# A change to a kernel

A Trainium2 kernel in raw Bass. Each change is traced through the code before it is run; then its result is given, and at the end why.

## The inputs

From the reference program:

~~~python
kernel_name = 'mk_flamingo_gated_d2_seqx_r8_0d72a5'
~~~

The reference program's inputs, by name, type and shape:

~~~text
x: float32 [4, 256, 256]
ctx_1024: float32 [4, 256, 128]
g_xattn: float32 [2]
g_ffn: float32 [2]
L0_xattn_in_proj_w: float32 [256, 128]
L0_xattn_conv_w: float32 [256, 4]
L0_xattn_conv_b: float32 [256]
L0_xattn_x_proj_w: float32 [40, 256]
L0_xattn_dt_proj_w: float32 [256, 8]
L0_xattn_dt_proj_b: float32 [256]
L0_xattn_A_log: float32 [256, 16]
L0_xattn_D: float32 [256]
L0_ffn_w1: float32 [1024, 256]
L0_ffn_w2: float32 [256, 1024]
L1_xattn_Wq: float32 [256, 2048]
L1_xattn_Wk: float32 [128, 2048]
L1_xattn_Wv: float32 [128, 2048]
L1_xattn_Wo: float32 [2048, 256]
L1_xattn_gq: float32 [128]
L1_xattn_gk: float32 [128]
L1_ffn_gate_weight: float32 [8, 256]
L1_ffn_w_gate: float32 [8, 176, 256]
L1_ffn_w_up: float32 [8, 176, 256]
L1_ffn_w_down: float32 [8, 256, 176]
L1_ffn_sw_gate: float32 [352, 256]
L1_ffn_sw_up: float32 [352, 256]
L1_ffn_sw_down: float32 [256, 352]
~~~

## The kernel

This version passes the check below. Parts that the changes do not touch are left out, as marked.

~~~python
from contextlib import ExitStack
import numpy as np
import concourse.bass as bass
from concourse import mybir
F32 = mybir.dt.float32
F32R = mybir.dt.float32r
BF16 = mybir.dt.bfloat16
U32 = mybir.dt.uint32
ALU = mybir.AluOpType
ACT = mybir.ActivationFunctionType
AX = mybir.AxisListType
P = 128
B, S, DM = 4, 256, 256
DC = 128
T = B * S
NT = T // P
DI, NS, TAPS, DR = 256, 16, 4, 8
PAD = 4
CH = P // NS
ST = DI // CH
# ... lines 21 to 37 left out
AT = {
    "piece": -0.12, "piece_T": 2.18, "piece_pow": 0.835,
    "scores": 6.1, "head_max": 6.1, "probs_T": 8.21, "values": 9.81, "project_out": 10.31,
    "f_stat": 2.29, "f_norm": 2.79, "f_quant": 3.26, "f_xqT": 4.35, "f_up": 5.35, "f_square": 6.13, "f_peak": 7.14, "f_scale": 7.8, "f_scale2": 8.55, "f_round": 9.19,
    "f_hT": 9.53, "f_down": 10.2, "second": 2.94, "a_stat": 14.22, "a_xn": 15.22, "a_lnT": 16.53,
# ... lines 43 to 45 left out
    "m_stat": 10.53, "m_xn": 11.7, "m_T": 11.91, "m_route": 12.73, "m_pick": 13.31, "m_weight": 13.75, "m_spread": 14.49, "m_cwT": 15.97,
# ... lines 47 to 50 left out
END = 16 * B + 10.2
def plan():
    def at(base, k, *names):
        return [(base + AT[name], name, k) for name in names]
    for k in range(16 * B):
        if k < 2:
            yield AT["keys0"] + k, "piece", k
        else:
            yield from at(k, k, "piece")
        yield from at(k, k, "piece_T", "piece_pow", "scores", "head_max", "probs_T", "values", "project_out")
    for b in range(B):
        t, x0 = (0, "0") if b == 0 else (16 * (b - 1), "")
        for name in ("f_stat", "f_norm", "f_quant", "f_xqT", "a_stat", "a_xn", "a_lnT"):
            yield t + AT[name + x0], name, b
        for a in range(2):
            for name in ("f_up", "f_square", "f_peak", "f_scale", "f_scale2", "f_round", "f_hT", "f_down"):
                yield t + AT[name + x0] + AT["second" + x0] * a, name, 2 * b + a
        t = 16 * b + 15
        if b < B - 1:
            yield from at(t, b, "m_stat", "m_xn", "m_T", "m_route", "m_pick", "m_weight", "m_spread", "m_cwT")
    for name in ("m_stat", "m_xn", "m_T", "m_route", "m_pick", "m_weight", "m_spread", "m_cwT"):
        yield END + AT[name + "3"], name, B - 1
    for g in range(4):
        yield AT["G0"] + g, "G", g
    for b in range(B):
        yield AT["f_stat0"] + (-.1, .1, .8, .9)[b], "x1", b
    for n in range(5):
        yield AT["w_low0"] + .8 * n, "w_low", n
    yield END - 2, "w_split", 0
    yield END - 1.8, "w_split", 1
    yield END + .6, "w_split", 2
    yield END - 1.5, "x_split", 0
    yield END + AT["x_split1"], "x_split", 1
    for m, (ft, c) in enumerate(ORDER):
        yield from at(END + m, m, "gate", "up", "cw", "down")
        if c == 1 and ft + FIRST < FT:
            yield from at(END + m, ft + FIRST, "w_split")
# ... lines 88 to 94 stand in the diff
}
def in_order(engine, mine):
    after = AFTER.get(engine, {})
    for _, name, k in sorted(((t + after.get(name, 0), name, k) for t, name, k in plan() if name in mine), key=lambda e: e[0]):
        mine[name](k)
def build(nc, d):
    with ExitStack() as ctx:
        def sb(name, shape, dt=F32):
            return ctx.enter_context(nc.sbuf_tensor(name, shape, dt))
        def sem(name):
            return ctx.enter_context(nc.semaphore(name))
        ps = ctx.enter_context(nc.psum_tensor("ps", [P, 8, 512], F32))
        x = sb("x", [P, NT, DM])
        ctxn = sb("ctxn", [P, NT, DC])
        ctxH = sb("ctxH", [P, B, PAD + S], F32R)
        ctxL = sb("ctxL", [P, B, PAD + S], F32R)
        inT = sb("inT", [P, DI])
        cstage = sb("cstage", [P, 2048])
        u = sb("u", [P, 2, T])
        xp = sb("xp", [P, 2, 2 * P + DR])
        bcz = sb("bcz", [P, 4096])
        rA = sb("rA", [P, 8192], F32R)
        rK = sb("rK", [P, 4096], F32R)
        sel = sb("sel", [P, 8, P], F32R)
        nwin = sb("nwin", [P, 2 * P - CH])
        work = sb("work", [P, 9216])
# ... lines 121 to 126 stand in the diff
        ones = sb("ones", [P, P])
        acol = sb("acol", [P, ST])
        nacol = sb("nacol", [P, ST])
        dtw = sb("dtw", [DR, DI])
        ec = sb("ec", [P, 2, 3])
        gates = sb("gates", [P, 4])
        tg = sb("tg", [P, 4])
        gqk = sb("gqk", [P, 2])
        gkq = sb("gkq", [P, 1])
        st6 = sb("st6", [P, NT, 6])
        mv = sb("mv", [P, NT, 2])
        ve = sb("ve", [P, NT])
        rstd = sb("rstd", [P, NT])
        nb8 = sb("nb8", [P, NT])
# ... lines 141 to 143 left out
        q8 = sb("q8", [P, 10, NT])
# ... lines 145 to 155 left out
        rti = sb("rti", [P, NT, E], U32)
# ... lines 157 to 161 left out
        sz = bcz[:, 2 * T:4 * T].rearrange("p (i l) -> p i l", i=NT)
        XD = rA[:, 0:4096].rearrange("p (s t) -> p s t", s=4)
        XU = rA[:, 4096:8192].rearrange("p (s t) -> p s t", s=4)
        ctxTr = work[:, 0:T]
        selr = work[:, T:2 * T].rearrange("p (j m) -> p j m", j=8)
        dab = [work[:, 2048:3072], cstage[:, 0:1024]]
        dex = [work[:, 3072:4096], cstage[:, 1024:2048]]
        dlt = [work[:, 4096:5120], stage[:, 4096:5120]]
        dre = [work[:, 5120:6144], stage[:, 5120:6144]]
        dtl = work[0:DR, 8192:9216]
        dA = [work[:, i * T:(i + 1) * T] for i in (0, 1)]
        dBu = [work[:, i * T:(i + 1) * T] for i in (2, 3)]
        hb = [work[:, i * T:(i + 1) * T] for i in (4, 5)]
        hC = [work[:, i * T:(i + 1) * T] for i in (6, 7, 8)]
# ... lines 176 to 182 left out
        xl = uf[:, 0:512].rearrange("p (i c) -> p i c", i=2)
        xq = uf[:, 512:768].bitcast(BF16).rearrange("p (i c) -> p i c", i=2)
        xqT = uf[:, 768:1024].bitcast(BF16).rearrange("p (k t) -> p k t", k=2)
        w1q = w12q[:, 0, :].rearrange("p (k f) -> p k f", k=2)
        w2q = w12q[:, 1, :].rearrange("p (k o) -> p k o", k=FT0)
        Wqr = stage[:, 0:4096]
        Wkr = cstage[:, 0:2048]
        WqH = rA[:, 0:4096].rearrange("p (k n) -> p k n", k=2)
        WqL = rA[:, 4096:8192].rearrange("p (k n) -> p k n", k=2)
        WkH, WkL = rK[:, 0:2048], rK[:, 2048:4096]
        WvT = stage[:, 4096:6144].rearrange("p (h c) -> p h c", c=DC)
        kT = stage[:, 0:3072].rearrange("p (g h t) -> p g h t", g=RING, h=GRP)
        qT = stage[:, 3072:6144].rearrange("p (g h t) -> p g h t", g=RING, h=GRP)
# ... lines 196 to 202 stand in the diff
        xmL = rA[:, 2048:4096].rearrange("p (k t) -> p k t", k=2)
        wr = [bcz[:, 768 * i:768 * i + 768] for i in range(4)]
        wH = [rA[:, 4096:4864], rA[:, 5632:6400], rA[:, 7168:7936]]
        wL = [rA[:, 4864:5632], rA[:, 6400:7168], sel[:, :, :].rearrange("p j m -> p (j m)")[:, 0:768]]
        hH = [rK[:, 1024 * i:1024 * i + 512] for i in range(3)]
        hL = [rK[:, 1024 * i + 512:1024 * i + 1024] for i in range(3)]
        sg = [work[:, 512 * i:512 * i + 512] for i in range(2)]
        hm = [work[:, 1024 + 512 * i:1536 + 512 * i] for i in range(2)]
        yo = [work[:, 2048 + 512 * i:2560 + 512 * i].rearrange("p (i c) -> p i c", i=2) for i in range(4)]
        xm = work[:, 7936:8448].rearrange("p (i c) -> p i c", i=2)
        cwHL = work[:, 8448:8576].rearrange("p (i m) -> p i m", i=2)
        rt = work[:, 8576:8960].rearrange("p (i a e) -> p i a e", i=NT, a=6)
        xmf = cstage[:, :].rearrange("p (k t) -> p k t", k=2)
        cwTf = uf[0:64, 1024:2048]
        esel = xT[0:64].rearrange("p a b k t -> p (a b k t)")[:, 0:FTR * P]
        cwT = rK[0:64, 3072:4096]
        s = {}
        for name in ("ld_ctxT ld_wc ld_x ld_sel ld_xp ld_small ld_w ld_ctxn ld_wq ld_wk ld_wo ld_wv ld_moe0 ld_moe1 ld_moe2 "
                     "ld_moe3 ld_esel ld_out dve_chain "
                     "pool_init ctx_split conv_w sel_ready conv_done u_done zstat zpow znb sz_done xproj_done "
                     "dtl_evac bc_evac dpre_done dabs drelu dexp done_1p dln ddelta dhi_done dlo_done "
# ... lines 224 to 232 stand in the diff
        block = ctx.enter_context(nc.Block())
        @block.sync
        def _(sp):
            sp.dma_start(inT[:, :], d["inT"]).then_inc(s["ld_wc"], 16)
            sp.dma_start(cstage[:, 0:1024], d["cw"].partition_broadcast(P)).then_inc(s["ld_wc"], 16)
            sp.dma_start(ctxTr, d["ctxT"]).then_inc(s["ld_ctxT"], 16)
            sp.dma_start(ec[:, :, :], d["ec"]).then_inc(s["ld_small"], 16)
            sp.dma_start(gates[:, :], d["gates"].partition_broadcast(P)).then_inc(s["ld_small"], 16)
            sp.dma_start(x[:, :, :], d["x"].rearrange("b (h p) c -> p (b h) c", p=P)).then_inc(s["ld_x"], 16)
            sp.dma_start(xp[:, :, :], d["xp"]).then_inc(s["ld_xp"], 16)
            sp.dma_start(dtw[:, :], d["dtw"]).then_inc(s["ld_small"], 16)
            sp.dma_start(acol[:, :], d["acol"]).then_inc(s["ld_small"], 16)
            sp.dma_start(gqk[:, :], d["gqk"]).then_inc(s["ld_small"], 16)
            sp.dma_start(selr, d["sel"]).then_inc(s["ld_sel"], 16)
# ... lines 247 to 250 left out
            sp.dma_start(ctxn[:, :, :], d["ctx"].rearrange("b (h p) c -> p (b h) c", p=P)).then_inc(s["ld_ctxn"], 16)
            sp.dma_start(gw[:, :, :], d["gw"]).then_inc(s["ld_ctxn"], 16)
            sp.dma_start(iota8[:, :], d["iota8"]).then_inc(s["ld_ctxn"], 16)
            sp.dma_start(G[:, :, :].rearrange("p h o -> p (h o)"), d["Wo"]).then_inc(s["ld_wo"], 16)
# ... lines 255 to 258 left out
            sp.wait_ge(s["yT_done"], 2 * B)
            sp.dma_start(stage[:, 4096:6144], d["WvT"]).then_inc(s["ld_wv"], 16)
            sp.wait_ge(s["x2_done"], NT)
# ... lines 262 to 265 left out
            for b in range(B):
                sp.wait_ge(s["out_done"], 2 * b + 2)
                sp.dma_start(d["out"][b].rearrange("(h p) c -> p h c", p=P), yo[b]).then_inc(s["ld_out"], 16)
            sp.wait_ge(s["ld_out"], 16 * B)
# ... lines 270 to 273 left out
        def three(pe, out, pairs):
            terms = [(a, r) for aH, aL, rH, rL in pairs for a, r in ((aH, rH), (aH, rL), (aL, rH))]
            for n, (a, r) in enumerate(terms):
                last = pe.matmul(out, a, r, start=(n == 0), stop=(n == len(terms) - 1))
            return last
        @block.tensor
        def _(pe):
# ... lines 281 to 283 left out
            for et in range(2):
                for hf in range(2):
                    w_ = slice(et * P, et * P + P)
                    for z, (aw, r) in enumerate(((wcH, ctxH), (wcH, ctxL), (wcL, ctxH))):
# ... lines 288 to 291 left out
                        for j in range(TAPS):
                            c0 = PAD - (TAPS - 1) + j
                            last = pe.matmul(ps[:, 2 * et + hf, :], aw[:, j, w_], r[:, 2 * hf:2 * hf + 2, c0:c0 + S],
# ... lines 295 to 320 left out
            def nsum(t):
# ... lines 322 to 325 left out
                for hf in range(2):
                    if t == ST - 1:
# ... lines 328 to 330 left out
                    if t == ST - 1 or hf == 1:
                        last.then_inc(s["nsum_done"], 1)
            pe.wait_ge(s["sel_ready"], 1)
            for t in range(ST):
# ... lines 335 to 339 left out
                for hf in range(2):
                    last = pe.matmul(ps[:, hf, :], sel[:, j, :], XD[:, g, 512 * hf:512 * hf + 512], start=True, stop=True)
# ... lines 342 to 346 left out
                for hf in range(2):
                    last = pe.matmul(ps[:, 2 + 2 * (t % 2) + hf, :], sel[:, j, :], XU[:, g, 512 * hf:512 * hf + 512],
                                     start=True, stop=True)
                last.then_inc(s["ubc_done"], 1)
                if t >= NSUM_LAG:
                    nsum(t - NSUM_LAG)
            for t in range(ST - NSUM_LAG, ST):
                nsum(t)
            pe.wait_ge(s["exp_done"], ST)
            pe.wait_ge(s["dbu_done"], ST)
            pe.wait_ge(s["yg_done"], 1)
            for et in range(2):
                for b in range(B):
                    if et == 1:
                        pe.wait_ge(s["yg_done"], b + 2)
                    for lh in range(2):
                        last = pe.transpose(ps[:, b, lh * DM + et * P:lh * DM + et * P + P],
                                            yg[:, et, b * S + lh * P:b * S + lh * P + P], ident[:, :])
# ... lines 365 to 369 left out
            def f_xqT(b):
                pe.wait_ge(s["fq"], b + 1)
                take(7, "fqT_evac", b + 1)
                for k in range(2):
                    for i in range(2):
                        last = pe.transpose(ps[:, 7, :].bitcast(BF16)[:, k * S + i * P:k * S + i * P + P],
                                            xq[:, i, k * P:k * P + P], identb[:, :])
                last.then_inc(s["fqT_done"], 1)
            def f_up(i):
# ... lines 379 to 392 left out
            def f_down(i):
                pe.wait_ge(s["fT_evac"], i + 1)
                take(6, "x2_done", i + 1)
# ... lines 396 to 398 left out
            def value_out(g):
                if g == 0:
                    pe.wait_ge(s["ld_wo"], 16)
                    pe.wait_ge(s["ld_wv"], 16)
                    pe.wait_ge(s["x1_done"], B)
                for n in (2 * g, 2 * g + 1):
                    if n >= 2:
                        pe.wait_ge(s["G_evac"], n - 1)
                    for a in range(2):
                        last = pe.matmul(ps[:, 4 + n % 2, a * DM:(a + 1) * DM], WvT[:, 2 * n + a, :], G[:, 2 * n + a, :],
                                         start=True, stop=True)
                    last.then_inc(s["G_done"], 1)
            def a_lnT(b):
                pe.wait_ge(s["axn"], 2 * b + 2)
                take(7, "axTL", b + 1)
                for k in range(2):
                    for i in range(2):
                        last = pe.transpose(ps[:, 7, k * S + i * P:k * S + i * P + P], xn[:, i, k * P:k * P + P], ident[:, :])
                last.then_inc(s["axT_done"], 1)
            def piece(p):
# ... lines 419 to 423 left out
                if kind < 2:
                    if p == 0:
                        pe.wait_ge(s["wk_split"], 2)
                    a_ = slice(PAD + tt * P, PAD + tt * P + P)
                    pairs = [(ctxH[:, b, a_], ctxL[:, b, a_], WkH[:, n_], WkL[:, n_])]
                else:
                    pe.wait_ge(s["axTH"], b + 1)
                    pe.wait_ge(s["axTL"], b + 1)
                    pe.wait_ge(s["wqh"], 4)
                    pe.wait_ge(s["wql"], 4)
                    a_ = slice(tt * P, tt * P + P)
                    pairs = [(xT[:, b % 2, 0, k, a_], xT[:, b % 2, 1, k, a_], WqH[:, k, n_], WqL[:, k, n_]) for k in range(2)]
                three(pe, ps[:, 6, :], pairs).then_inc(s["piece_done"], 1)
            def piece_T(p):
# ... lines 438 to 442 left out
                for a in range(GRP):
                    last = pe.transpose(ps[:, 7, a * P:a * P + P], praw[p % 4][:, a * P:a * P + P], ident[:, :])
                last.then_inc(s["pT_done"], 1)
            def scores(n):
                G_, a = divmod(n, GRP)
                if a == 0:
                    pe.wait_ge(s["pT_evac"], 4 * G_ + 4)
                if n >= 2:
                    pe.wait_ge(s["exps"], 2 * (n - 1))
                for qt in range(2):
                    last = pe.matmul(ps[:, n % 2, qt * S:qt * S + S], qT[:, G_ % RING, a, qt * P:qt * P + P],
                                     kT[:, G_ % RING, a, :], start=True, stop=True)
                last.then_inc(s["sc_done"], 1)
# ... lines 456 to 462 stand in the diff
                                            Pb[n % 4][:, qt, kt * P:kt * P + P], ident[:, :])
                last.then_inc(s["PT_done"], 1)
            def values(n):
# ... lines 466 to 478 stand in the diff
                if h == 0 and b >= 1:
                    pe.wait_ge(s["x3_done"], b)
                for qt in range(2):
                    last = pe.matmul(ps[:, 5, qt * DM:qt * DM + DM], Us[n % 3][:, qt * P:qt * P + P], G[:, h, :],
                                     start=(h == 0 and qt == 0), stop=(h == H - 1), skip_group_check=True)
                last.then_inc(s["y_done"], 1)
            def m_T(b):
                pe.wait_ge(s["mxn"], 2 * b + 2)
                take(7, "mxT_evac", b + 1)
                for k in range(2):
                    for i in range(2):
                        last = pe.transpose(ps[:, 7, k * S + i * P:k * S + i * P + P], xm[:, i, k * P:k * P + P], ident[:, :])
                last.then_inc(s["mxT_done"], 1)
            def m_route(b):
# ... lines 493 to 505 left out
            def product(m, which, bank):
# ... lines 507 to 509 left out
                return three(pe, ps[0:rows, bank, :],
# ... lines 511 to 513 left out
            def gate(m):
                ft, c = ORDER[m]
                if m == 0:
                    pe.wait_ge(s["U_evac"], 16 * B)
                    pe.wait_ge(s["x3_done"], B)
                    pe.wait_ge(s["raw_done"], 16 * B)
# ... lines 520 to 528 left out
                if m >= 1:
                    pe.wait_ge(s["m1_done"], m)
                product(m, 1, 5).then_inc(s["up_mm"], 1)
            def cw(m):
                ft, c = ORDER[m]
                t_ = slice(c * 512, c * 512 + 512)
                if ft < FTR:
                    pe.wait_ge(s["cwc"], c + 1)
                    if m >= 1:
                        pe.wait_ge(s["m2_done"], m)
                    pe.matmul(ps[:, 6, :], esel[:, ft * P:ft * P + P], cwT[:, t_], start=True, stop=True).then_inc(s["cw_mm"], 1)
            def down(m):
                ft, c = ORDER[m]
                rows = min(P, FALL - ft * P)
# ... lines 543 to 549 stand in the diff
                    terms = ((hH[m % 3], wH[ft % FIRST]), (hH[m % 3], wL[ft % FIRST]), (hL[m % 3], wH[ft % FIRST]))
                    for z, (a, w) in enumerate(terms):
                        last = pe.matmul(ps[:, i // 2, (i % 2) * DM:(i % 2) * DM + DM], a[0:rows, a_], w[0:rows, 512:768],
                                         start=(ft == 0 and z == 0 and i % 2 == 0), stop=(ft == FT - 1 and z == 2),
                                         skip_group_check=True)
                last.then_inc(s["down_done"], 1)
            mine = dict(piece=piece, scores=scores, piece_T=piece_T, probs_T=probs_T, project_out=project_out, values=values,
                        f_xqT=f_xqT, f_up=f_up, f_hT=f_hT, f_down=f_down, G=value_out, a_lnT=a_lnT, m_T=m_T, m_route=m_route,
                        m_cwT=m_cwT, gate=gate, up=up, cw=cw, down=down)
            in_order("pe", mine)
        @block.scalar
        def _(act):
            act.wait_ge(s["ld_ctxT"], 16)
            act.copy(ctxH[:, :, PAD:], ctxTr.rearrange("p (b l) -> p b l", b=B)).then_inc(s["ctx_split"], 1)
# ... lines 564 to 566 left out
            act.copy(identb[:, :], ident[:, :]).then_inc(s["gate_done"], 1)
# ... lines 568 to 578 left out
            act.copy(dtl, ps[0:DR, 0:2, :].rearrange("p a n -> p (a n)")).then_inc(s["dtl_evac"], 1)
# ... lines 580 to 598 left out
            def soft_hi(part):
# ... lines 600 to 603 left out
                act.copy(XD[r_, 2 * et + half, c_], dlt[et][r_, c_]).then_inc(s["dhi_done"], 1)
                act.wait_ge(s["ddelta"], 2 * c + 2)
                act.copy(XU[r_, 2 * et + half, c_], dab[et][r_, c_]).then_inc(s["dhi_done"], 1)
# ... lines 607 to 612 left out
            act.copy(Bs, ps[:, 6:8, :].rearrange("p a n -> p (a n)")).then_inc(s["bc_evac"], 1)
# ... lines 614 to 616 left out
            act.copy(Cs, ps[:, 6:8, :].rearrange("p a n -> p (a n)")).then_inc(s["bc_evac"], 1)
# ... lines 618 to 620 left out
            for t in range(ST):
# ... lines 622 to 624 left out
                act.activation(dA[t % 2].rearrange("p (b l) -> p b l", b=B)[:, :, 1:S],
                               ps[:, 0:2, :].rearrange("p a (b l) -> p (a b) l", b=2)[:, :, 1:S], ACT.Exp,
# ... lines 627 to 639 left out
            def f_up(i):
# ... lines 641 to 644 left out
                    act.wait_ge(s["mm1_done"], 2 * i + n + 1)
                    act.activation(g1[:, 512 * n:512 * n + 512], ps[:, 6 + n, :], ACT.Gelu, scale=q8[:, 6, i:i + 1]
                                   ).then_inc(s["g1_done"], 1)
                act.wait_ge(s["g1_done"], 2 * i + 2)
                if i >= 2:
                    act.wait_ge(s["fhq"], i - 1)
                act.activation(g2[i % 2], g1, ACT.Gelu).then_inc(s["fact"], 1)
            def f_square(i):
                act.wait_ge(s["fact"], 2 * i + 1)
                act.activation(g1, g2[i % 2], ACT.Square, accum_out=q8[:, 7, i:i + 1]).then_inc(s["fact"], 1)
            def value_out(g):
                for n in (2 * g, 2 * g + 1):
                    act.wait_ge(s["G_done"], n + 1)
# ... lines 658 to 665 stand in the diff
            def a_lnT(b):
                act.wait_ge(s["axT_done"], b + 1)
                if b >= 2:
                    act.wait_ge(s["piece_done"], 16 * (b - 1))
                act.copy(xT[:, b % 2, 0, :, :].rearrange("p k t -> p (k t)"), ps[:, 7, :]).then_inc(s["axTH"], 1)
            def piece(p):
                act.wait_ge(s["piece_done"], p + 1)
                if p >= 4:
                    act.wait_ge(s["pT_done"], p - 3)
                    act.wait_ge(s["psq_done"], p - 3)
                act.copy(praw[p % 4], ps[:, 6, :]).then_inc(s["raw_done"], 1)
            def softmax(n):
                act.wait_ge(s["hmax"], 2 * n + 2)
                if n >= 4:
                    act.wait_ge(s["PT_done"], n - 3)
                for qt in range(2):
                    act.activation(Pb[n % 4][:, qt, :], ps[:, n % 2, qt * S:qt * S + S], ACT.Exp,
                                   bias=hs[:, n % 4, 2 + qt:3 + qt], scale=rq[:, (n // GRP) % RING, n % GRP, qt:qt + 1],
                                   accum_out=hs[:, n % 4, 4 + qt:5 + qt]).then_inc(s["exps"], 1)
            def PT_half(n):
# ... lines 686 to 692 stand in the diff
                    act.activation(rt[:, i, 0, :], ps[:, 7, i * E:i * E + E], ACT.Exp, bias=rt[:, i, 4, 0:1],
                                   accum_out=rt[:, i, 4, 1:2]).then_inc(s["rexp"], 1)
            def x_split(c):
                act.wait_ge(s["mxT_evac"], 2 * c + 2)
                act.wait_ge(s["piece_done"], 16 * B)
                for k in range(2):
                    act.copy(xmH[:, k, c * 512:c * 512 + 512], xmf[:, k, c * 512:c * 512 + 512]).then_inc(s["xmh"], 1)
            def w_split(ft):
                act.wait_ge(s[f"ld_moe{ft % 4}"], 16 * (ft // 4 + 1))
                act.wait_ge(s["piece_done"], 16 * B)
                if ft >= FIRST:
                    act.wait_ge(s["down_done"], ORDER.index((ft - FIRST, 1)) + 1)
                act.copy(wH[ft % FIRST], wr[ft % 4]).then_inc(s["wsplit"], 1)
            def silu(m):
                rows = min(P, FALL - ORDER[m][0] * P)
                act.wait_ge(s["gate_mm"], m + 1)
                if m == 0:
                    act.wait_ge(s["pT_done"], 16 * B)
                    act.wait_ge(s["psq_done"], 16 * B)
# ... lines 712 to 714 left out
            def hidden_hi(m):
# ... lines 716 to 722 left out
                act.copy(hH[m % 3][0:rows, :], hm[m % 2][0:rows, :]).then_inc(s["hH_done"], 1)
            mine = dict(piece=piece, scores=softmax, probs_T=PT_half, f_stat=f_stat, f_up=f_up, f_square=f_square, G=value_out, a_lnT=a_lnT,
                        m_route=m_route, x_split=x_split, w_split=w_split, gate=silu, cw=hidden_hi)
            in_order("act", mine)
        @block.vector
        def _(dve):
# ... lines 729 to 738 left out
            dve.tensor_tensor(ctxL[:, :, PAD:], ctxTr.rearrange("p (b l) -> p b l", b=B), ctxH[:, :, PAD:].bitcast(F32), ALU.subtract
                              ).then_inc(s["ctx_split"], 1)
            dve.wait_ge(s["conv_w"], 2)
            dve.tensor_tensor(wcL, wc, wcH.bitcast(F32), ALU.subtract).then_inc(s["conv_w"], 1)
# ... lines 743 to 753 left out
            stats(range(NT), "zstat", 0)
# ... lines 755 to 757 left out
            dve.tensor_copy(sel[:, :, :], selr).then_inc(s["sel_ready"], 1)
# ... lines 759 to 775 left out
            def soft_1p(c):
                et, c_ = SOFT[c]
                dve.wait_ge(s["done_1p"], c + 1)
                link(dve.scalar_tensor_tensor(dex[et][:, c_], dab[et][:, c_], 1.0, dex[et][:, c_], ALU.subtract, ALU.subtract))
                dve.wait_ge(s["drelu"], c + 1)
                link(dve.tensor_tensor(dex[et][:, c_], dre[et][:, c_], dex[et][:, c_], ALU.subtract))
# ... lines 782 to 787 left out
            def soft_lo(part):
# ... lines 789 to 793 left out
                dve.tensor_tensor(XD[o_, 2 * et + half, c_], dlt[et][r_, c_], XD[r_, 2 * et + half, c_].bitcast(F32),
                                  ALU.subtract).then_inc(s["dlo_done"], 1)
                dve.wait_ge(s["ddelta"], 2 * c + 2)
                dve.wait_ge(s["dhi_done"], 2 * part + 2)
                dve.tensor_tensor(XU[o_, 2 * et + half, c_], dab[et][r_, c_], XU[r_, 2 * et + half, c_].bitcast(F32),
                                  ALU.subtract).then_inc(s["dlo_done"], 1)
# ... lines 800 to 808 left out
            def dbu(t):
                dve.wait_ge(s["ubc_done"], t + 1)
# ... lines 811 to 817 left out
            def y_last(b):
                c_ = slice(b * S, b * S + S)
                dve.wait_ge(s["nsum_done"], ST + b // 2)
                dve.scalar_tensor_tensor(yg[:, 1, c_], u[:, 1, c_], ec[:, 1, 2:3], ps[:, 6 + b // 2, (b % 2) * S:(b % 2) * S + S],
# ... lines 822 to 829 left out
            def y_gate(et):
                dve.wait_ge(s["yevac"], et + 1)
                dve.wait_ge(s["sz_done"], NT)
                ygv = yg[:, et, :].rearrange("p (b l) -> p b l", b=B)
                dve.tensor_tensor(ygv, ygv, sz.rearrange("p (b h) l -> p h b l", h=2)[:, et], ALU.mult).then_inc(s["yg_done"], 1)
            dbu(0)
            for t in range(ST):
                if t + 1 < ST:
# ... lines 838 to 854 left out
            def x1(b):
# ... lines 856 to 858 left out
                dve.wait_ge(s["yT_done"], B + b + 1)
                x_ = x[:, 2 * b:2 * b + 2, :].rearrange("p i c -> p (i c)")
                dve.scalar_tensor_tensor(x_, ps[:, b, :], tg[:, 0:1], x_, ALU.mult, ALU.add).then_inc(s["x1_done"], 1)
            def f_stat(b):
# ... lines 863 to 865 left out
            def f_norm(b):
# ... lines 867 to 870 left out
                for i in range(2):
                    dve.tensor_scalar(xl[:, i, :], x[:, 2 * b + i, :], mv[:, 2 * b + i, 0:1], rstd[:, 2 * b + i:2 * b + i + 1],
                                      ALU.subtract, ALU.mult).then_inc(s["fxl"], 1)
# ... lines 874 to 881 left out
            def f_quant(b):
                z = slice(2 * b, 2 * b + 2)
                if b == 0:
                    link(dve.tensor_scalar(k2[:, :], mw[:, 1:2], tg[:, 1:2], 1.0 / 127.0, ALU.mult, ALU.mult))
                dve.wait_ge(s["fxl"], 2 * b + 2)
                link(dve.tensor_reduce(q8[:, 2, z], xl, AX.X, ALU.max, apply_absolute_value=True))
                dve.wait_ge(s["fpow"], 2 * b + 2)
                row_scales(q8[:, 1, z], q8[:, 2, z], z, DM)
                row_steps(q8[:, 1, z], z, DM)
                dve.tensor_scalar(q8[:, 6, z], q8[:, 3, z], mw[:, 0:1], 1.0 / 127.0, ALU.mult, ALU.mult).then_inc(s["fscale"], 1)
                for i in range(2):
                    link(dve.tensor_scalar(xl[:, i, :], xl[:, i, :], q8[:, 5, 2 * b + i:2 * b + i + 1], MAGIC, ALU.mult, ALU.add))
                dve.tensor_scalar(xq.rearrange("p i c -> p (i c)"), xl.rearrange("p i c -> p (i c)"), MAGIC, None, ALU.subtract
                                  ).then_inc(s["fq"], 1)
            def w_low(n):
                if n == 0:
# ... lines 898 to 903 stand in the diff
                    dve.wait_ge(s["wqh"], n)
                    dve.tensor_tensor(WqL[:, k, 1024 * c:1024 * c + 1024], Wqr[:, 1024 * (n - 1):1024 * n],
                                      WqH[:, k, 1024 * c:1024 * c + 1024].bitcast(F32), ALU.subtract).then_inc(s["wql"], 1)
            def f_xqT(b):
                dve.wait_ge(s["fqT_done"], b + 1)
                dve.tensor_copy(xqT.rearrange("p k t -> p (k t)"), ps[:, 7, :].bitcast(BF16)[:, 0:512]).then_inc(s["fqT_evac"], 1)
            def f_peak(i):
                dve.wait_ge(s["fact"], 2 * i + 1)
                link(dve.tensor_reduce(q8[:, 2, i:i + 1], g2[i % 2], AX.X, ALU.max, apply_absolute_value=True))
            def f_scale(i):
                i_ = slice(i, i + 1)
                dve.wait_ge(s["fpow2"], i + 1)
                row_scales(q8[:, 8, i_], q8[:, 2, i_], i_, INNER)
# ... lines 917 to 920 left out
            def f_round(i):
# ... lines 922 to 924 left out
                dve.tensor_scalar(hq, g2[i % 2], MAGIC, None, ALU.subtract).then_inc(s["fhq"], 1)
# ... lines 926 to 928 left out
            def f_down(i):
                dve.wait_ge(s["mm2_done"], i + 1)
                dve.scalar_tensor_tensor(x[:, i, :], ps[:, 6, 0:DM], q8[:, 9, i:i + 1], x[:, i, :], ALU.mult, ALU.add
                                         ).then_inc(s["x2_done"], 1)
            def a_ln(b):
                dve.wait_ge(s["x2_done"], 2 * b + 2)
                stats(range(2 * b, 2 * b + 2), "aln", 5 * b)
            def a_xn(b):
                dve.wait_ge(s["apow"], b + 1)
                for i in range(2):
                    dve.tensor_scalar(xn[:, i, :], x[:, 2 * b + i, :], mv[:, 2 * b + i, 0:1], rstd[:, 2 * b + i:2 * b + i + 1],
                                      ALU.subtract, ALU.mult).then_inc(s["axn"], 1)
            def a_lnT(b):
                dve.wait_ge(s["axTH"], b + 1)
                dve.tensor_tensor(xT[:, b % 2, 1, :, :].rearrange("p k t -> p (k t)"), ps[:, 7, :],
                                  xT[:, b % 2, 0, :, :].rearrange("p k t -> p (k t)").bitcast(F32), ALU.subtract
                                  ).then_inc(s["axTL"], 1)
            def piece_stats(p):
                dve.wait_ge(s["psq_done"], p + 1)
                if p >= 4:
                    dve.wait_ge(s["prv_done"], p - 3)
                dve.tensor_reduce(rr[:, p % 4, :], psq[p % 2].rearrange("p (a c) -> p a c", a=GRP), AX.X, ALU.add
                                  ).then_inc(s["prs"], 1)
                dve.wait_ge(s["prs"], 2 * p + 1)
                dve.tensor_scalar(rr[:, p % 4, :], rr[:, p % 4, :], 1.0 / P, EPS, ALU.mult, ALU.add).then_inc(s["prs"], 1)
            def piece_evac(p):
# ... lines 955 to 958 left out
                if G_ >= RING:
                    dve.wait_ge(s["sc_done"], GRP * (G_ - RING + 1))
                if p == 0:
                    dve.wait_ge(s["wql"], 4)
                    dve.wait_ge(s["G_done"], H // 2)
                if kind < 2:
                    dve.tensor_scalar(dst, src, gkq[:, 0:1], None, ALU.mult).then_inc(s["pT_evac"], 1)
                else:
                    dve.tensor_copy(dst, src).then_inc(s["pT_evac"], 1)
            def head_max(n):
                dve.wait_ge(s["sc_done"], n + 1)
                if n >= 4:
                    dve.wait_ge(s["pnorm_done"], n - 3)
                dve.tensor_reduce(hs[:, n % 4, 0:2], ps[:, n % 2, :].rearrange("p (a k) -> p a k", a=2), AX.X, ALU.max
                                  ).then_inc(s["hmax"], 1)
                dve.wait_ge(s["hmax"], 2 * n + 1)
                if n % GRP == 0:
                    dve.wait_ge(s["prv_done"], 4 * (n // GRP) + 4)
                dve.scalar_tensor_tensor(hs[:, n % 4, 2:4], hs[:, n % 4, 0:2], -1.0, rq[:, (n // GRP) % RING, n % GRP, :],
                                         ALU.mult, ALU.mult).then_inc(s["hmax"], 1)
# ... lines 979 to 984 stand in the diff
                    dve.wait_ge(s["y_done"], n - 2)
                dve.tensor_copy(Us[n % 3], ps[:, 4, 0:S]).then_inc(s["U_evac"], 1)
            def x3(b):
                dve.wait_ge(s["y_done"], H * (b + 1))
                x_ = x[:, 2 * b:2 * b + 2, :].rearrange("p i c -> p (i c)")
                dve.scalar_tensor_tensor(x_, ps[:, 5, :], tg[:, 2:3], x_, ALU.mult, ALU.add).then_inc(s["x3_done"], 1)
            def y_ready(n):
                if n % H == H - 1:
                    x3(n // H)
            def m_ln(b):
                dve.wait_ge(s["x3_done"], b + 1)
                stats(range(2 * b, 2 * b + 2), "mln", 5 * b)
            def m_xn(b):
                dve.wait_ge(s["mpow"], b + 1)
                for i in range(2):
                    dve.tensor_scalar(xm[:, i, :], x[:, 2 * b + i, :], mv[:, 2 * b + i, 0:1], rstd[:, 2 * b + i:2 * b + i + 1],
                                      ALU.subtract, ALU.mult).then_inc(s["mxn"], 1)
            def m_T(b):
                dve.wait_ge(s["mxT_done"], b + 1)
                dve.tensor_copy(xmf[:, :, b * S:b * S + S], ps[:, 7, :].rearrange("p (k t) -> p k t", k=2)).then_inc(s["mxT_evac"], 1)
            def m_route(b):
# ... lines 1006 to 1025 left out
            def m_spread(b):
# ... lines 1027 to 1036 left out
                dve.tensor_tensor(cwHL[:, :, 32:32 + E], rt[:, z, 5, :], cwR[:, :, :].bitcast(F32), ALU.subtract
                                  ).then_inc(s["cw_ready"], 1)
            def m_cwT(b):
                dve.wait_ge(s["cwT_done"], b + 1)
                dve.tensor_copy(cwTf[:, b * S:b * S + S], ps[0:64, 7, 0:S]).then_inc(s["cwT_evac"], 1)
                if b == 1:
                    dve.wait_ge(s["cwT_evac"], 2)
                if b == B - 1:
                    dve.wait_ge(s["cwT_evac"], B)
                    dve.tensor_copy(cwT[:, 512:1024], cwTf[:, 512:1024]).then_inc(s["cwc"], 1)
            def x_split(c):
                for k in range(2):
                    dve.wait_ge(s["xmh"], 2 * c + k + 1)
                    dve.tensor_tensor(xmL[:, k, c * 512:c * 512 + 512], xmf[:, k, c * 512:c * 512 + 512],
                                      xmH[:, k, c * 512:c * 512 + 512].bitcast(F32), ALU.subtract).then_inc(s["xml"], 1)
                if c == 0:
                    dve.wait_ge(s["piece_done"], 16 * B)
                    dve.tensor_copy(cwT[:, 0:512], cwTf[:, 0:512]).then_inc(s["cwc"], 1)
            def w_split(ft):
                dve.wait_ge(s["wsplit"], ft + 1)
                dve.tensor_tensor(wL[ft % FIRST], wr[ft % 4], wH[ft % FIRST].bitcast(F32), ALU.subtract).then_inc(s["wsplitL"], 1)
            def gated(m):
                rows = min(P, FALL - ORDER[m][0] * P)
                dve.wait_ge(s["silu_done"], m + 1)
                dve.wait_ge(s["up_mm"], m + 1)
                if m >= 2:
                    dve.wait_ge(s["hL_done"], m - 1)
                    dve.wait_ge(s["hH_done"], m - 1)
                ins = dve.tensor_tensor(hm[m % 2][0:rows, :], ps[0:rows, 5, :], sg[m % 2][0:rows, :], ALU.mult)
                ins.then_inc(s["m1_done"], 1)
            def weighted(m):
                rows = min(P, FALL - ORDER[m][0] * P)
                hm_ = hm[m % 2][0:rows, :]
                if m < 2 * FTR:
# ... lines 1071 to 1077 stand in the diff
                        w_split=w_split, up=gated, cw=weighted)
            in_order("dve", mine)
            for b in range(B):
                dve.wait_ge(s["down_done"], 2 * FT - 1 + b // 2)
                for i in range(2):
                    dve.scalar_tensor_tensor(yo[b][:, i, :], ps[:, b, i * DM:i * DM + DM], tg[:, 3:4], x[:, 2 * b + i, :],
                                             ALU.mult, ALU.add).then_inc(s["out_done"], 1)
        @block.gpsimd
        def _(pool):
            pool.memset(ctxH[:, :, 0:PAD].bitcast(F32), 0.0).then_inc(s["pool_init"], 1)
            pool.memset(ctxL[:, :, 0:PAD].bitcast(F32), 0.0).then_inc(s["pool_init"], 1)
            pool.memset(phalf[:, :], 0.5).then_inc(s["pool_init"], 1)
            pool.memset(nhalf[:, :], -0.5).then_inc(s["pool_init"], 1)
            pool.memset(nmagic[:, :], -MAGIC).then_inc(s["pool_init"], 1)
            pool.memset(ones[:, :], 1.0).then_inc(s["pool_init"], 1)
            pool.wait_ge(s["pool_init"], 6)
            pool.wait_ge(s["zstat"], 2 * NT + 1)
            pool.tensor_tensor(rstd[:, :], ve[:, :], nhalf[:, 0:NT], ALU.pow).then_inc(s["zpow"], 1)
            pool.wait_ge(s["sel_ready"], 1)
            pool.wait_ge(s["ctx_split"], 2)
            for i in range(2):
                pool.memset(dA[i].rearrange("p (b l) -> p b l", b=B)[:, :, 0:1], 0.0).then_inc(s["pool_init"], 1)
# ... lines 1100 to 1103 left out
            for t in range(ST):
# ... lines 1105 to 1107 left out
                if t < ST - 1:
# ... lines 1109 to 1113 left out
            pool.wait_ge(s["sz_done"], NT)
            def f_stat(b):
# ... lines 1116 to 1133 left out
            def square(p):
                pool.wait_ge(s["raw_done"], p + 1)
                if p >= 2:
                    pool.wait_ge(s["prs"], 2 * (p - 2) + 1)
                pool.tensor_tensor(psq[p % 2], praw[p % 4], praw[p % 4], ALU.mult).then_inc(s["psq_done"], 1)
            def piece_pow(p):
                G_, kind = divmod(p, 4)
                pool.wait_ge(s["prs"], 2 * p + 2)
                if kind >= 2:
                    if G_ >= RING:
                        pool.wait_ge(s["exps"], 2 * GRP * (G_ - RING + 1))
# ... lines 1145 to 1147 left out
                pool.tensor_tensor(dst, rr[:, p % 4, :], nhalf[:, 0:GRP], ALU.pow).then_inc(s["prv_done"], 1)
                if kind < 2:
                    pool.wait_ge(s["prv_done"], p + 1)
# ... lines 1151 to 1153 left out
            def normalise(n):
                pool.wait_ge(s["hrec"], n + 1)
                pool.tensor_tensor(Pb[n % 4], Pb[n % 4], hs[:, n % 4, 6:8].unsqueeze(2).to_broadcast([P, 2, S]), ALU.mult
                                   ).then_inc(s["pnorm_done"], 1)
            def w_split(ft):
                if ft == 0:
                    pool.wait_ge(s["piece_done"], 16 * B)
                    pool.dma_start(esel, d["esel"]).then_inc(s["ld_esel"], 16)
            def expert(m):
                rows = min(P, FALL - ORDER[m][0] * P)
                pool.wait_ge(s["hH_done"], m + 1)
                pool.tensor_tensor(hL[m % 3][0:rows, :], hm[m % 2][0:rows, :], hH[m % 3][0:rows, :].bitcast(F32), ALU.subtract
                                   ).then_inc(s["hL_done"], 1)
            mine = dict(piece=square, piece_pow=piece_pow, scores=normalise, f_stat=f_stat, f_norm=f_norm2, f_peak=f_chain,
                        a_stat=a_ln, m_stat=m_ln, w_split=w_split, cw=expert)
            in_order("pool", mine)
def kernel(**inputs):
    import concourse.bacc as bacc
# ... lines 1172 to 1177 left out
    sel = np.stack([(p % 64 == 8 * j + m // NS) for j in range(8)], 1).astype(np.float32)
# ... lines 1179 to 1197 left out
    alog = a["L0_xattn_A_log"].reshape(ST, P).T
    arrays = {
        "x": a["x"], "ctx": a["ctx_1024"],
        "ctxT": c(a["ctx_1024"].reshape(T, DC).T),
        "inT": c(a["L0_xattn_in_proj_w"].T),
        "cw": c(a["L0_xattn_conv_w"].T.reshape(-1)),
        "ec": c(np.stack([a["L0_xattn_conv_b"], a["L0_xattn_dt_proj_b"], a["L0_xattn_D"]], 1).reshape(2, P, 3).transpose(1, 0, 2)),
        "gates": c(np.array([a["g_xattn"][0], a["g_ffn"][0], a["g_xattn"][1], a["g_ffn"][1]])),
        "xp": c(xpT), "dtw": c(a["L0_xattn_dt_proj_w"].T), "acol": c(alog),
        "gqk": c(np.stack([a["L1_xattn_gq"], a["L1_xattn_gk"]], 1)),
        "sel": sel, "nwin": nwin, "ident": np.eye(P, dtype=np.float32),
        "w1": c(rows(a["L0_ffn_w1"].T, 2).reshape(P, -1)), "w2": c(rows(a["L0_ffn_w2"].T, FT0).reshape(P, -1)),
        "Wq": c(rows(a["L1_xattn_Wq"], 2).reshape(P, -1)), "Wk": a["L1_xattn_Wk"],
        "WvT": c(a["L1_xattn_Wv"].reshape(DC, H, P).transpose(2, 1, 0).reshape(P, -1)),
        "Wo": c(rows(a["L1_xattn_Wo"], H).reshape(P, -1)),
# ... lines 1213 to 1219 stand in the diff
    r_ = run_bass_kernel_spmd(nc, [{"in_" + n: v for n, v in arrays.items()}], core_ids=[0])
    return r_.results[0]["out"]
~~~

## The check

Each version is built for the chip and then run in the instruction-level simulator with its race detector on. The run must end, and the outputs must be finite and agree with the reference within bounds. A version can fail by a data race, a semaphore race, a deadlock, NaN or inf, wrong values, a read of memory that it has not written, or a refusal by the build. The simulator fills memory that was never written with NaN and refuses most reads of bytes that still belong to an earlier tile.

## Change 1, to the kernel above

~~~diff
--- before.py
+++ after.py
@@ -88,7 +88,7 @@
 AFTER = {
     "act": {"piece": 0.13, "scores": 0.4, "probs_T": 0.5, "f_up": 0.22, "f_stat": -0.28, "G": 0.69, "a_lnT": 0.35, "m_route": -0.17,
             "x_split": 0.06, "w_split": 0.25, "gate": 0.55, "cw": 0.4},
-    "dve": {"piece": 0.65, "head_max": 0.2, "scores": 0.715, "piece_T": 0.13, "values": 0.39, "project_out": 0.08, "f_xqT": 0.1,
+    "dve": {"piece": 0.65, "head_max": 0.2, "scores": 0.715, "probs_T": 0.7, "piece_T": 0.13, "values": 0.39, "project_out": 0.08, "f_xqT": 0.1,
             "f_hT": 0.16, "f_down": 0.32, "a_lnT": 0, "m_T": 0.23, "m_route": 0.38, "m_cwT": -0.15, "x_split": 0.6, "w_split": 0.03,
             "up": 0.315, "cw": 0.16},
     "pool": {"f_norm": 0.02, "piece": 0.19, "scores": 1.24, "cw": 0.5, "f_peak": 0.12, "f_stat": -0.05, "a_stat": 0.14, "m_stat": 0.58},
@@ -121,6 +121,8 @@
         stage = sb("stage", [P, 6144])
         w12q = sb("w12q", [P, 2, 2048], BF16)
         G = sb("G", [P, H, DM])
+        PTr = sb("PTr", [P, 5, 512], F32R)
+        ctxnL = sb("ctxnL", [P, NT, DC], F32R)
         xT = sb("xT", [P, 2, 2, 2, S], F32R)
         ident = sb("ident", [P, P])
         identb = sb("identb", [P, P], BF16)
@@ -196,7 +198,9 @@
         praw = [work[:, 512 * i:512 * i + 512] for i in range(4)]
         psq = [work[:, 2048 + 512 * i:2560 + 512 * i] for i in range(2)]
         Pb = [work[:, 3072 + 512 * i:3584 + 512 * i].rearrange("p (q k) -> p q k", q=2) for i in range(4)]
-        PT = [work[:, 5120 + 512 * i:5632 + 512 * i].rearrange("p (k q) -> p k q", k=2) for i in range(3)]
+        PTH = [PTr[:, i, :].rearrange("p (k q) -> p k q", k=2) for i in range(3)]
+        PTL = [PTr[:, 3 + i, :].rearrange("p (k q) -> p k q", k=2) for i in range(2)]
+        ctxnH = sel
         Us = [work[:, 6656 + 256 * i:6912 + 256 * i] for i in range(3)]
         xn = work[:, 7424:7936].rearrange("p (i c) -> p i c", i=2)
         xmH = rA[:, 0:2048].rearrange("p (k t) -> p k t", k=2)
@@ -224,9 +228,9 @@
                      "wabs wsum_done iw_done round0 round1 wq_done nacol_done gate_done "
                      "dbc_done ubc_done exp_done dbu_done scan_done hc_done nsum_done yevac yg_done yT_done x1_done "
                      "fst fpow fnorm fxl fscale fq fqT_done fqT_evac mm1_done g1_done fact fpow2 fhq fT_done fT_evac mm2_done "
-                     "x2_done prs prv_done G_done G_evac wk_split wqh wql "
+                     "x2_done cn_split prs prv_done G_done G_evac wk_split wqh wql "
                      "aln apow axn axT_done axTH axTL piece_done raw_done psq_done pnorm pT_done pT_evac "
-                     "sc_done hmax exps hrec pnorm_done PT_done PT_evac U_done U_evac y_done x3_done "
+                     "sc_done hmax exps hrec pnorm_done PT_done PT_high PT_low U_done U_evac y_done x3_done "
                      "mln mpow mxn mxT_done mxT_evac cwz rl_done rneg rexp cw_ready cwT_done cwT_evac cwc xmh xml wsplit wsplitL "
                      "gate_mm up_mm cw_mm silu_done m1_done m2_done hH_done hL_done down_done out_done").split():
             s[name] = sem(name)
@@ -456,7 +460,7 @@
             def probs_T(n):
                 pe.wait_ge(s["pnorm_done"], n + 1)
                 if n >= 2:
-                    pe.wait_ge(s["PT_evac"], n - 1)
+                    pe.wait_ge(s["PT_low"], n - 1)
                 for kt in range(2):
                     for qt in range(2):
                         last = pe.transpose(ps[:, 2 + n % 2, kt * S + qt * P:kt * S + qt * P + P],
@@ -466,13 +470,13 @@
                 b = n // H
                 if n == 0:
                     pe.wait_ge(s["G_evac"], H // 2)
-                    pe.wait_ge(s["ld_ctxn"], 48)
-                pe.wait_ge(s["PT_evac"], n + 1)
+                    pe.wait_ge(s["cn_split"], 2)
+                pe.wait_ge(s["PT_high"], n + 1)
+                pe.wait_ge(s["PT_low"], n + 1)
                 if n >= 1:
                     pe.wait_ge(s["U_evac"], n)
-                for kt in range(2):
-                    last = pe.matmul(ps[:, 4, 0:S], ctxn[:, 2 * b + kt, :], PT[n % 3][:, kt, :], start=(kt == 0), stop=(kt == 1))
-                last.then_inc(s["U_done"], 1)
+                three(pe, ps[:, 4, 0:S], [(ctxnH[:, 2 * b + kt, :], ctxnL[:, 2 * b + kt, :], PTH[n % 3][:, kt, :], PTL[n % 2][:, kt, :])
+                                          for kt in range(2)]).then_inc(s["U_done"], 1)
             def project_out(n):
                 b, h = divmod(n, H)
                 pe.wait_ge(s["U_evac"], n + 1)
@@ -543,7 +547,7 @@
                 pe.wait_ge(s["hL_done"], m + 1)
                 if m == 0:
                     pe.wait_ge(s["exps"], 2 * 16 * B)
-                    pe.wait_ge(s["PT_evac"], 16 * B)
+                    pe.wait_ge(s["PT_low"], 16 * B)
                 for tt in range(4):
                     i = 4 * c + tt
                     a_ = slice(tt * P, tt * P + P)
@@ -658,8 +662,10 @@
                     act.copy(G[:, 2 * n:2 * n + 2, :].rearrange("p a n -> p (a n)"), ps[:, 4 + n % 2, :]).then_inc(s["G_evac"], 1)
             def f_stat(b):
                 if b == 0:
+                    act.wait_ge(s["ld_ctxn"], 48)
+                    act.wait_ge(s["ubc_done"], ST)
+                    act.copy(ctxnH[:, :, :], ctxn[:, :, :]).then_inc(s["cn_split"], 1)
                     act.wait_ge(s["ld_wq"], 16)
-                    act.wait_ge(s["ubc_done"], ST)
                     for n in range(4):
                         k, c = divmod(n, 2)
                         act.copy(WqH[:, k, 1024 * c:1024 * c + 1024], Wqr[:, 1024 * n:1024 * n + 1024]).then_inc(s["wqh"], 1)
@@ -686,7 +692,7 @@
                 act.wait_ge(s["PT_done"], n + 1)
                 if n >= 3:
                     act.wait_ge(s["U_done"], n - 2)
-                act.copy(PT[n % 3].rearrange("p k q -> p (k q)"), ps[:, 2 + n % 2, :]).then_inc(s["PT_evac"], 1)
+                act.copy(PTH[n % 3].rearrange("p k q -> p (k q)"), ps[:, 2 + n % 2, :]).then_inc(s["PT_high"], 1)
             def m_route(b):
                 act.wait_ge(s["rneg"], 2 * b + 2)
                 for i in range(2 * b, 2 * b + 2):
@@ -898,6 +904,8 @@
                     dve.wait_ge(s["ld_wk"], 16)
                     link(dve.tensor_copy(WkH, Wkr))
                     dve.tensor_tensor(WkL, Wkr, WkH.bitcast(F32), ALU.subtract).then_inc(s["wk_split"], 2)
+                    dve.wait_ge(s["cn_split"], 1)
+                    dve.tensor_tensor(ctxnL[:, :, :], ctxn[:, :, :], ctxnH[:, :, :].bitcast(F32), ALU.subtract).then_inc(s["cn_split"], 1)
                     link(dve.tensor_scalar(gkq[:, :], gqk[:, 0:1], gqk[:, 1:2], float(P) ** -0.5, ALU.mult, ALU.mult))
                 else:
                     k, c = divmod(n - 1, 2)
@@ -979,6 +987,12 @@
             def head_recip(n):
                 dve.wait_ge(s["exps"], 2 * n + 2)
                 dve.reciprocal(hs[:, n % 4, 6:8], hs[:, n % 4, 4:6]).then_inc(s["hrec"], 1)
+            def PT_low(n):
+                dve.wait_ge(s["PT_high"], n + 1)
+                if n >= 2:
+                    dve.wait_ge(s["U_done"], n - 1)
+                dve.tensor_tensor(PTL[n % 2].rearrange("p k q -> p (k q)"), ps[:, 2 + n % 2, :],
+                                  PTH[n % 3].rearrange("p k q -> p (k q)").bitcast(F32), ALU.subtract).then_inc(s["PT_low"], 1)
             def U_out(n):
                 dve.wait_ge(s["U_done"], n + 1)
                 if n >= 3:
@@ -1071,7 +1085,7 @@
                     dve.wait_ge(s["m1_done"], m + 1)
                     dve.wait_ge(s["cw_mm"], m + 1)
                     dve.tensor_tensor(hm_, ps[0:rows, 6, :], hm_, ALU.mult).then_inc(s["m2_done"], 1)
-            mine = dict(x1=x1, piece=piece_stats, head_max=head_max, scores=head_recip, piece_T=piece_evac, values=U_out,
+            mine = dict(x1=x1, piece=piece_stats, head_max=head_max, scores=head_recip, probs_T=PT_low, piece_T=piece_evac, values=U_out,
                         project_out=y_ready, f_stat=f_stat, f_norm=f_norm, w_low=w_low, f_quant=f_quant, f_xqT=f_xqT, f_peak=f_peak,
                         f_scale=f_scale, f_scale2=f_scale2, f_round=f_round, f_hT=f_hT, f_down=f_down, a_stat=a_ln, a_xn=a_xn, a_lnT=a_lnT,
                         m_stat=m_ln, m_xn=m_xn, m_T=m_T, m_route=m_route, m_pick=m_pick, m_weight=m_weight, m_spread=m_spread, m_cwT=m_cwT, x_split=x_split,
@@ -1213,7 +1227,7 @@
         "gw": c(rows(a["L1_ffn_gate_weight"].T, 2)), "iota8": np.tile(np.arange(E, dtype=np.float32), (P, 1)),
         "moe": moe, "esel": esel,
     }
-    nc = bacc.Bacc("TRN2", target_bir_lowering=False, num_devices=1)
+    nc = bacc.Bacc("TRN2", target_bir_lowering=False, num_devices=1, dynamic_dma_scratch_size=2048)
     d = {n: nc.dram_tensor("in_" + n, v.shape, mybir.dt.from_np(v.dtype), kind="ExternalInput").ap() for n, v in arrays.items()}
     d["out"] = nc.dram_tensor("out", (B, S, DM), F32, kind="ExternalOutput").ap()
     build(nc, d)
~~~

### Trace

1. The hunks in order.
- AFTER for the vector queue gains `"probs_T": 0.7`.
- Two SBUF tensors are added: `PTr` [128,5,512] F32R and `ctxnL` [128,8,128] F32R.
- The `PT` views in `work` 5120:6656 become `PTH` (three slots) and `PTL` (two slots) in `PTr`; `ctxnH = sel`.
- Semaphores: `cn_split`, `PT_high` and `PT_low` are added, `PT_evac` is removed.
- PE `probs_T`, `values` and `down` wait on the new names; `values` runs six split matmuls into bank 4.
- ACT `f_stat(0)` writes `ctxnH`; ACT `PT_half` writes `PTH` and increments `PT_high`.
- DVE `w_low(0)` writes `ctxnL`; a new DVE `PT_low` reads banks 2/3 and `PTH`, writes `PTL`, and is entered in `mine`.
- The builder gets `dynamic_dma_scratch_size=2048`.

2. Space. `PTr` is 5*512*4 = 10240 bytes per partition and `ctxnL` is 4096, so 14336 are added. The scratch drops from the 16 KiB that the Trainium skill's SBUF page gives for the descriptor carveout to 2048, which frees 14336. The sums cancel exactly. The printed large tensors come to about 206240 bytes before the change and 220576 after, against 229376 - 2048 = 227328. The small tensors left out fit as they did. The only printed Pool DMA is `esel`, 64 partitions of one row each; nothing printed shows it outgrowing the smaller ring.

3. Does `ctxnH` overwrite `sel` while PE still reads it? ACT waits `act.wait_ge(s["ubc_done"], ST)`, ST = 32. On each trip the `XD` matmul with `sel[:, j, :]` precedes the `XU` one that increments, and the Tensor engine page has matmuls complete in program order. The printed readers of `sel` are finished. The source `ctxn` is covered by `act.wait_ge(s["ld_ctxn"], 48)`, the same 48 that PE used to wait for.

4. `sel` is also `wL[2]`. Is it overwritten while `values` still reads `ctxnH`? DVE `w_split(2)` sits at END + 0.6 + 0.03 = 74.83. DVE `U_out(63)` sits at 63 + 9.81 + 0.39 = 73.20 and waits `U_done` 64, which follows the last read. The vector queue order with that wait closes it.

5. `cn_split`: ACT brings it to 1, DVE waits 1 and brings it to 2, PE waits 2. The increments are in a fixed order, so no wait is met by the wrong one. `ctxnL` is written before PE's first read, and all of `ctxnH` before that.

6. Slots. `PT_low(n)` writes `PTL[n % 2]` after `U_done` n-1, so `values(n-2)`, the slot's last reader, is done. For n = 2 that is `values(0)`. `PT_half(n)` rewrites `PTH[n % 3]` after `U_done` n-2, so `values(n-3)` is done, and that one had waited `PT_low` n-2, so DVE's read of the slot is done too. Slots are safe.

7. PSUM banks 2/3. ACT reads bank 2 + n % 2, then DVE reads it after `PT_high` n+1, so the two engines do not meet there. PE rewrites the bank in `probs_T(n+2)` after `PT_low` n+1, and `down(0)` waits `PT_low` 64. A DVE subtract has one PSUM input and one SBUF input, which is legal; F32R output and `bitcast(F32)` input follow the form of `ctxL`. The six matmuls have one start and one stop in `three`.

8. Now queue order, since each engine runs its items sorted by plan time. For `probs_T` item n: PE 8.21 + n, ACT 8.71 + n, DVE 8.91 + n, and PE `values` at 9.81 + n. The new edges among these go forward in time: PT_done, then PT_high, then PT_low, then `values`. For n = 0 the four times are 8.21, 8.71, 8.91, 9.81. Nothing stops these alone.

9. A forward edge is safe only if neither queue holds an item that waits backward in time. Does ACT hold one? AFTER has act `"m_route": -0.17` and dve `"m_route": 0.38`. For b = 0 the base is t = 15, so `m_route` is at 15 + 12.73 = 27.73: ACT at 27.56, PE at 27.73, DVE at 28.11. ACT `m_route(0)` begins with `act.wait_ge(s["rneg"], 2 * b + 2)`, that is 2.

10. Who raises `rneg`? The DVE body (lines 1006 to 1025) is left out. ACT uses `bias=rt[:, i, 4, 0:1]` on `ps[:, 7, i * E:i * E + E]`, the logits that PE `m_route` writes, so a per-tile negated maximum of those logits has to come after PE 27.73. Pool's `mine` has no `m_route`, Pool cannot read PSUM, and ACT waits before anything printed in its own routine. The producer is therefore DVE `m_route` at 28.11 or a still later DVE item. That is an inference from the printed wait and operands.

11. Items in the window 27.56 to 28.11. ACT after 27.56: `PT_half(19)` at 19 + 8.71 = 27.71. DVE before 28.11: the new `PT_low(19)` at 27.91, which waits `dve.wait_ge(s["PT_high"], 20)`. The twentieth `PT_high` comes from ACT `PT_half(19)`.

12. Followed through: DVE stops at `PT_low(19)` for ACT's `PT_half(19)`. ACT stands earlier at `m_route(0)` for `rneg` 2. `rneg` comes from DVE at 28.11, behind `PT_low(19)`. Each queue is in order, so neither moves. This is a closed cycle on every schedule.

13. Did the old version have this cycle? Its DVE items in the window that need ACT are `head_recip(21)` at 27.815, whose ACT softmax is at 27.50, ahead of 27.56, and `piece_stats(27)` at 27.53, whose ACT copy is at 27.01. Neither depends on ACT past 27.56; `PT_half(19)` was needed only by PE `values(19)` at 28.81. The vector queue reached 28.11 freely. The new DVE item makes the loop. The same times recur for b = 1 and 2, shifted by 16.

14. Weighing: space, slots, banks and the `sel` reuse close. The circular wait between ACT `m_route(0)` and DVE `PT_low(19)` is met first and does not depend on timing. The remaining doubt is the unseen line that raises `rneg`. The forecast is a deadlock around item 19.

Verdict before the run: it deadlocks (chance of passing: 8 in 100).

### Result

The version deadlocked.

~~~text
DeadlockException: Deadlock detected!
simulate(): machine quiescent with 17 timeline(s) still parked — deadlock:
  Core 0: ACT waits for DVE, DVE waits for ACT.
  Core 0: ACT is stuck at I-4555 (Activation, kernel.py:699): rneg (Sem216) is 0 and must be >= 2. DVE I-6427 (TensorReduce, kernel.py:1023) would add 1, but comes 2 instructions after I-6424, where DVE is stuck; 7 more instructions would add to it.
  Core 0: DVE is stuck at I-6424 (EventSemaphore, just before kernel.py:994): PT_high (Sem203) is 19 and must be >= 20. ACT I-4559 (TensorCopy, kernel.py:695) would add 1, but comes 3 instructions after I-4555, where ACT is stuck; 44 more instructions would add to it.
  Core 0: PL is stuck at I-8261 (EventSemaphore, just be
~~~

## Trying a fix

Step 12 found this fault. ACT I-4555 is its `m_route(0)`, with `rneg` 0 of 2; DVE I-6424 is `PT_low(19)`, with `PT_high` 19 of 20, ahead of I-6427, which raises `rneg`. The PL line is cut. The vector offset 0.7 sets it off.

~~~diff
--- before.py
+++ after.py
@@ -89,5 +89,5 @@
     "act": {"piece": 0.13, "scores": 0.4, "probs_T": 0.5, "f_up": 0.22, "f_stat": -0.28, "G": 0.69, "a_lnT": 0.35, "m_route": -0.17,
             "x_split": 0.06, "w_split": 0.25, "gate": 0.55, "cw": 0.4},
-    "dve": {"piece": 0.65, "head_max": 0.2, "scores": 0.715, "probs_T": 0.7, "piece_T": 0.13, "values": 0.39, "project_out": 0.08, "f_xqT": 0.1,
+    "dve": {"piece": 0.65, "head_max": 0.2, "scores": 0.715, "probs_T": 0.95, "piece_T": 0.13, "values": 0.39, "project_out": 0.08, "f_xqT": 0.1,
             "f_hT": 0.16, "f_down": 0.32, "a_lnT": 0, "m_T": 0.23, "m_route": 0.38, "m_cwT": -0.15, "x_split": 0.6, "w_split": 0.03,
             "up": 0.315, "cw": 0.16},
~~~

`PT_low(19)` moves to 28.16, behind DVE `m_route(0)` at 28.11, so `rneg` can rise; the gap repeats for b = 1 and 2. PE `values(19)` at 28.81 and `probs_T(21)` at 29.21 still come later. `PT_low(63)` at 72.16 stays ahead of `w_split(0)` at 72.23. No count or space changes. The remaining risk is a backward wait in a left-out line, or a fault after item 19 that the deadlock hid. Chance of passing: 88 in 100.

The patched version passed the check.

The pass confirms that the moved DVE item ends the circular wait and shows no second fault; the patched version was not run on a chip. The patch cures the fault and keeps the whole change. It gives up the earlier place of `PT_low` and clears DVE `m_route` by only 0.05 plan units. The other gap, 0.07 to `w_split(0)`, only keeps their order; nothing printed shows that the swapped order would fail. ACT's `"probs_T": 0.5` is another place: 0.3, untried, would put `PT_half(19)` at 27.51, ahead of 27.56.

## Why change 1 failed

The rule, from `in_order`, is that each engine executes its sorted list in order. Before the change the vector queue had no wait on ACT's probability copy; PE held those waits. The Trainium skill's architecture page gives each engine its own stream, synchronised only through semaphores, so a chip would hang too (not run).

The trace in hindsight. The forecast was right, for the right cause: steps 10 to 12 hold, and so do the times in step 9. The opening sentence of step 9 is too strict. A queue may hold an item that waits backward in time: the patched version keeps ACT `m_route(0)` at 27.56 waiting for DVE at 28.11, and it passes. The fault needs the two waits to cross. Two details of step 13 are also false. It lists among "DVE items in the window" the entry "`piece_stats(27)` at 27.53"; its own window is 27.56 to 28.11, so that item lies just before it. It also says `PT_half(19)` "was needed only by PE `values(19)`"; in the old code PE `probs_T(21)` at 29.21 waited for `PT_evac` 20 as well, and `down(0)` for 64. All of these waits are on PE, none on DVE. The conclusion there stands, since `head_recip(21)` at 27.815 waits on ACT work at 27.50. Step 10 rested on left-out lines for the producer of `rneg`; the message settles it as a DVE TensorReduce behind the stuck wait. The patched version keeps the same buffers and waits, so its pass agrees with steps 2 to 7 in the simulator.

To carry over. When a statically ordered queue gains an item that waits on another engine, look at every item in which that other engine waits back on this queue, directly or through a third engine. The two waits deadlock when the other engine's wait stands ahead of the producer that the new item needs, while the new item stands ahead of the producer that the other wait needs. Breaking either of these two orders removes that cycle.
